# Staging of the table high parts during the hi/lo split: PSUM buffers in place of reused SBUF weight space, and the waits that went with it

A Trainium2 kernel in raw Bass, reviewed for correctness before it was run.

## The reference

~~~python
import numpy as np
import jax
import jax.numpy as jnp
def _softmax(x, axis=-1):
    return jax.nn.softmax(x, axis=axis)
def _gelu(x):
    return jax.nn.gelu(x, approximate=True)
def _silu(x):
    return jax.nn.silu(x)
def _sigmoid(x):
    return jax.nn.sigmoid(x)
def _layernorm(x, axis=-1, eps=1e-05):
    m = jnp.mean(x, axis=axis, keepdims=True)
    v = jnp.var(x, axis=axis, keepdims=True)
    return (x - m) / jnp.sqrt(v + eps)
def _scatter_add(tgt, idx, src, axis=0):
    return tgt.at[idx].add(src)
def _segment_sum(src, seg, n):
    return jax.ops.segment_sum(src, seg, n)
kernel_name = 'mk_dlrm_tower_d1_rec_r8_31a26a'
def setup_inputs(seed: int=0):
    np.random.seed(seed)
    _w = jnp.asarray
    def _rec_inputs():
        import jax
        import jax.numpy as jnp
        _tk = jax.random.key(seed)
        ids = jnp.stack([jax.random.randint(jax.random.fold_in(_tk, 200 + f), (2048,), 0, v, jnp.int32) for f, v in enumerate([12500, 12500, 1000, 1250, 12500, 12500, 1000, 1000, 1250, 12500, 1000, 125000, 12500, 12500, 1250, 12500, 1000, 12500, 1250, 1000, 1000, 1000, 1000, 1000, 1000, 1000])], axis=1)
        tbl_0 = 0.05 * jax.random.normal(jax.random.fold_in(_tk, 500 + 0), (12500, 128), jnp.float32)
        tbl_1 = 0.05 * jax.random.normal(jax.random.fold_in(_tk, 500 + 1), (12500, 128), jnp.float32)
        tbl_2 = 0.05 * jax.random.normal(jax.random.fold_in(_tk, 500 + 2), (1000, 128), jnp.float32)
        tbl_3 = 0.05 * jax.random.normal(jax.random.fold_in(_tk, 500 + 3), (1250, 128), jnp.float32)
        tbl_4 = 0.05 * jax.random.normal(jax.random.fold_in(_tk, 500 + 4), (12500, 128), jnp.float32)
        tbl_5 = 0.05 * jax.random.normal(jax.random.fold_in(_tk, 500 + 5), (12500, 128), jnp.float32)
        tbl_6 = 0.05 * jax.random.normal(jax.random.fold_in(_tk, 500 + 6), (1000, 128), jnp.float32)
        tbl_7 = 0.05 * jax.random.normal(jax.random.fold_in(_tk, 500 + 7), (1000, 128), jnp.float32)
        tbl_8 = 0.05 * jax.random.normal(jax.random.fold_in(_tk, 500 + 8), (1250, 128), jnp.float32)
        tbl_9 = 0.05 * jax.random.normal(jax.random.fold_in(_tk, 500 + 9), (12500, 128), jnp.float32)
        tbl_10 = 0.05 * jax.random.normal(jax.random.fold_in(_tk, 500 + 10), (1000, 128), jnp.float32)
        tbl_11 = 0.05 * jax.random.normal(jax.random.fold_in(_tk, 500 + 11), (125000, 128), jnp.float32)
        tbl_12 = 0.05 * jax.random.normal(jax.random.fold_in(_tk, 500 + 12), (12500, 128), jnp.float32)
        tbl_13 = 0.05 * jax.random.normal(jax.random.fold_in(_tk, 500 + 13), (12500, 128), jnp.float32)
        tbl_14 = 0.05 * jax.random.normal(jax.random.fold_in(_tk, 500 + 14), (1250, 128), jnp.float32)
        tbl_15 = 0.05 * jax.random.normal(jax.random.fold_in(_tk, 500 + 15), (12500, 128), jnp.float32)
        tbl_16 = 0.05 * jax.random.normal(jax.random.fold_in(_tk, 500 + 16), (1000, 128), jnp.float32)
        tbl_17 = 0.05 * jax.random.normal(jax.random.fold_in(_tk, 500 + 17), (12500, 128), jnp.float32)
        tbl_18 = 0.05 * jax.random.normal(jax.random.fold_in(_tk, 500 + 18), (1250, 128), jnp.float32)
        tbl_19 = 0.05 * jax.random.normal(jax.random.fold_in(_tk, 500 + 19), (1000, 128), jnp.float32)
        tbl_20 = 0.05 * jax.random.normal(jax.random.fold_in(_tk, 500 + 20), (1000, 128), jnp.float32)
        tbl_21 = 0.05 * jax.random.normal(jax.random.fold_in(_tk, 500 + 21), (1000, 128), jnp.float32)
        tbl_22 = 0.05 * jax.random.normal(jax.random.fold_in(_tk, 500 + 22), (1000, 128), jnp.float32)
        tbl_23 = 0.05 * jax.random.normal(jax.random.fold_in(_tk, 500 + 23), (1000, 128), jnp.float32)
        tbl_24 = 0.05 * jax.random.normal(jax.random.fold_in(_tk, 500 + 24), (1000, 128), jnp.float32)
        tbl_25 = 0.05 * jax.random.normal(jax.random.fold_in(_tk, 500 + 25), (1000, 128), jnp.float32)
        _rk = jax.random.fold_in(_tk, 7)
        r_dense = -0.000520686 + 1.00062 * jax.random.normal(jax.random.fold_in(_rk, 101), (2048, 128), jnp.float32)
        W_top1 = 0.0456912 * jax.random.normal(jax.random.fold_in(_tk, 801), (479, 512), jnp.float32)
        W_top2 = 0.0441942 * jax.random.normal(jax.random.fold_in(_tk, 802), (512, 256), jnp.float32)
        W_top3 = 0.0625 * jax.random.normal(jax.random.fold_in(_tk, 803), (256, 1), jnp.float32)
        b_top1 = jnp.zeros((512,), jnp.float32)
        b_top2 = jnp.zeros((256,), jnp.float32)
        return (r_dense, ids, tbl_0, tbl_1, tbl_2, tbl_3, tbl_4, tbl_5, tbl_6, tbl_7, tbl_8, tbl_9, tbl_10, tbl_11, tbl_12, tbl_13, tbl_14, tbl_15, tbl_16, tbl_17, tbl_18, tbl_19, tbl_20, tbl_21, tbl_22, tbl_23, tbl_24, tbl_25, W_top1, b_top1, W_top2, b_top2, W_top3)
    r_dense, ids, tbl_0, tbl_1, tbl_2, tbl_3, tbl_4, tbl_5, tbl_6, tbl_7, tbl_8, tbl_9, tbl_10, tbl_11, tbl_12, tbl_13, tbl_14, tbl_15, tbl_16, tbl_17, tbl_18, tbl_19, tbl_20, tbl_21, tbl_22, tbl_23, tbl_24, tbl_25, W_top1, b_top1, W_top2, b_top2, W_top3 = _rec_inputs()
    def _L0_rec_setup():
        import jax, jax.numpy as jnp
        import numpy as np
        B, NUM_EMBS, D = (2048, 26, 128)
        key = jax.random.key(seed)
        k1, k2 = jax.random.split(key)
        dense = jax.random.normal(k1, (B, D), dtype=jnp.float32)
        embs = jax.random.normal(k2, (B, NUM_EMBS, D), dtype=jnp.float32)
        return {'dense': dense, 'embs': embs}
    _L0_rec_all = _L0_rec_setup()
    _L0_rec_in = {k: v for k, v in _L0_rec_all.items() if k in ()}
    del _L0_rec_all
    return {'r_dense': r_dense, 'ids': ids, 'tbl_0': tbl_0, 'tbl_1': tbl_1, 'tbl_2': tbl_2, 'tbl_3': tbl_3, 'tbl_4': tbl_4, 'tbl_5': tbl_5, 'tbl_6': tbl_6, 'tbl_7': tbl_7, 'tbl_8': tbl_8, 'tbl_9': tbl_9, 'tbl_10': tbl_10, 'tbl_11': tbl_11, 'tbl_12': tbl_12, 'tbl_13': tbl_13, 'tbl_14': tbl_14, 'tbl_15': tbl_15, 'tbl_16': tbl_16, 'tbl_17': tbl_17, 'tbl_18': tbl_18, 'tbl_19': tbl_19, 'tbl_20': tbl_20, 'tbl_21': tbl_21, 'tbl_22': tbl_22, 'tbl_23': tbl_23, 'tbl_24': tbl_24, 'tbl_25': tbl_25, 'W_top1': W_top1, 'b_top1': b_top1, 'W_top2': W_top2, 'b_top2': b_top2, 'W_top3': W_top3}
def reference(r_dense, ids, tbl_0, tbl_1, tbl_2, tbl_3, tbl_4, tbl_5, tbl_6, tbl_7, tbl_8, tbl_9, tbl_10, tbl_11, tbl_12, tbl_13, tbl_14, tbl_15, tbl_16, tbl_17, tbl_18, tbl_19, tbl_20, tbl_21, tbl_22, tbl_23, tbl_24, tbl_25, W_top1, b_top1, W_top2, b_top2, W_top3):
    import jax
    import jax.numpy as jnp
    def _L0_rec_ref(dense, embs):
        import jax, jax.numpy as jnp
        import numpy as np
        B, NUM_EMBS, D = (2048, 26, 128)
        T = jnp.concatenate([dense[:, None, :], embs], axis=1)
        N = T.shape[1]
        Z = jnp.einsum('bnd,bmd->bnm', T, T)
        iu0, iu1 = jnp.triu_indices(N, k=1)
        return Z[:, iu0, iu1]
    e = jnp.stack([tbl_0[ids[:, 0]], tbl_1[ids[:, 1]], tbl_2[ids[:, 2]], tbl_3[ids[:, 3]], tbl_4[ids[:, 4]], tbl_5[ids[:, 5]], tbl_6[ids[:, 6]], tbl_7[ids[:, 7]], tbl_8[ids[:, 8]], tbl_9[ids[:, 9]], tbl_10[ids[:, 10]], tbl_11[ids[:, 11]], tbl_12[ids[:, 12]], tbl_13[ids[:, 13]], tbl_14[ids[:, 14]], tbl_15[ids[:, 15]], tbl_16[ids[:, 16]], tbl_17[ids[:, 17]], tbl_18[ids[:, 18]], tbl_19[ids[:, 19]], tbl_20[ids[:, 20]], tbl_21[ids[:, 21]], tbl_22[ids[:, 22]], tbl_23[ids[:, 23]], tbl_24[ids[:, 24]], tbl_25[ids[:, 25]]], axis=1)
    z = _L0_rec_ref(r_dense, e)
    z = z.reshape(z.shape[0], -1)
    h = jnp.concatenate([z, r_dense], axis=1)
    h = jnp.maximum(h @ W_top1 + b_top1, 0.0)
    h = jnp.maximum(h @ W_top2 + b_top2, 0.0)
    y = h @ W_top3
    return y
_drawn_inputs = setup_inputs
def setup_inputs(seed=0):
    import zlib
    import numpy as np
    out = dict(_drawn_inputs(seed))
    spreads = {'b_top1': (0.0, 0.1), 'b_top2': (0.0, 0.1)}
    factors = {}
    for name, (base, spread) in spreads.items():
        noise = np.random.default_rng([zlib.crc32(name.encode()), seed]).standard_normal(out[name].shape)
        drawn = base * np.exp(spread * noise) if base else spread * noise
        out[name] = jnp.asarray(drawn.astype(out[name].dtype))
    for name, factor in factors.items():
        out[name] = (out[name] * factor).astype(out[name].dtype)
    return out
~~~

## The kernel before

This version passed the check below.

Parts that the change does not touch are left out, as marked.

~~~python
from contextlib import ExitStack
import concourse.bass as bass
from concourse import mybir
F32 = mybir.dt.float32
F32R = mybir.dt.float32r
F16 = mybir.dt.float16
I32 = mybir.dt.int32
U32 = mybir.dt.uint32
ALU = mybir.AluOpType
ACT = mybir.ActivationFunctionType
P = 128
ONEHOT = 10
RING = 4
MAX_ROUND = 4
LOW_BITS = 12
BLOCKS = 4
def plan(table_rows):
    nt = len(table_rows)
    least = min(table_rows)
    small = [f for f in range(nt) if table_rows[f] == least]
    first = ONEHOT - 7
    onehot = sorted(small[-7:] + small[:first])
    runs = []
    for n in range(nt + 1):
        if n - 1 in onehot:
            continue
        if runs and runs[-1][-1] == n - 1 and len(runs[-1]) < MAX_ROUND:
            runs[-1].append(n)
        else:
            runs.append([n])
    return onehot, runs[1:] + runs[:1]
# ... lines 32 to 45 left out
def dlrm_tower(nc, r_dense, ids, tables, W1, b1, W2, b2, W3, out):
    B, NT = ids.shape
    D = r_dense.shape[1]
    F1, F2 = W1.shape[1], W2.shape[1]
    NV = NT + 1
    HALF = (NV - 1) // 2
    PAIRS = NV * HALF
    TILES = B // P
    UNITS = TILES // 2
    END = UNITS - 1
    Q = 2 * P
    NJ, NI = 4, P // 4
    PER = NI // BLOCKS
    F1C, F2C = F1 // P, F2 // P
    PC = -(-PAIRS // P)
    MC = NV // PC
    KP = MC * HALF
    K = ONEHOT
    LOOKS_FIRST = ((1, 0), (3, 2), (5, 4), (6, 7), (8,), (9,))
    LOOKS = ((0, 2), (4, 6), (7, 8), (9, 1), (3,), (5,))
    WHOLE = (1, 3, 5)
    IDS_PLACE = 7
    onehot, rounds = plan([t.shape[0] for t in tables])
    NR = len(rounds)
    flat = [n for r in rounds for n in r]
    place = {n: i for i, n in enumerate(flat)}
    dense_round = [r for r in range(NR) if 0 in rounds[r]][0]
    V = tables[onehot[0]].shape[0]
    CH = 8
    VP = V // CH
    VP16 = VP // 16 * 16
    assert VP * CH == V and VP <= P and V <= 2048 and D == P and F1C == 4 and F2C == 2 and K % 2 == 0
    assert NV % 2 == 1 and MC * PC == NV and KP <= P and 2 * PER * NV <= 512 and dense_round == NR - 1
    w1_pieces = pair_weight_pieces(NV, HALF, MC)
    STORED = 16 * NJ
    SHUFFLED = 16 * (PC + 1)
    WEIGHTS = 16 * (len(w1_pieces) + 5)
    dots = nc.dram_tensor("dots", (2, NV, NV, Q), F32, kind="Internal").ap()
    dots_last = nc.dram_tensor("dots_last", (2, NV, NV, P), F32, kind="Internal").ap()
    ids_rows = nc.dram_tensor("ids_rows", (UNITS, K, Q), F16, kind="Internal").ap()
    with ExitStack() as ctx:
        def sb(name, shape, dt):
            return ctx.enter_context(nc.sbuf_tensor(name, shape, dt))
        def psum(name, shape, dt):
            return ctx.enter_context(nc.psum_tensor(name, shape, dt))
        def sem(name):
            return ctx.enter_context(nc.semaphore(name))
        T = sb("T", [P, 3, P, NV], F32)
        tab_hi = sb("tab_hi", [P, K, CH, D], F32R)
        tab_lo = sb("tab_lo", [P, K, CH, D], F32R)
        hot = sb("hot", [P, 2, CH, Q], F32R)
        rows = sb("rows", [P, 2, len(flat), D], F32)
        gram = sb("gram", [P, 2, NV, Q // NJ], F32)
        pairs = sb("pairs", [P, 2, PC, Q], F32)
        dense = sb("dense", [P, 2, Q], F32)
        w1 = sb("w1", [P, PC + 1, F1], F32)
        w2 = sb("w2", [P, F1C, F2], F32)
        w3 = sb("w3", [P, F2C], F32)
        bias1 = sb("bias1", [P, F1C], F32)
        bias2 = sb("bias2", [P, F2C], F32)
        h1 = sb("h1", [P, F1C, Q], F32)
        h2 = sb("h2", [P, F2C, 2, P], F32)
        y = sb("y", [P, TILES], F32)
        ids_all = sb("ids_all", [P, TILES, NT], I32)
        ids_first = sb("ids_first", [P, NT], I32)
        ids_near = sb("ids_near", [P, 2, K, Q], F16)
        ident = sb("ident", [P, P], F32)
        minus_row = sb("minus_row", [P, 1], F32)
        spare = T[:, 2].rearrange("p q n -> p (q n)")
        ids_hot = spare[:, 2 * CH * D:2 * CH * D + K * (TILES - 1) + P]
        ident_half = spare[0:K, 5 * CH * D // 2:5 * CH * D // 2 + P * K // 2].bitcast(F16).rearrange("p (k o) -> p k o", k=K)
        ids_t = rows[:, 1, IDS_PLACE:].rearrange("p n d -> p (n d)").bitcast(F16)[0:K, 0:B]
        def table_at(region, first):
            return region[:, first:first + CH * D].rearrange("p (c d) -> p c d", c=CH)
        gram_flat = gram[:].rearrange("p s n q -> p (s n q)")
        raw_slots = [table_at(spare, 0), table_at(spare, CH * D), table_at(gram_flat, 2 * CH * D)]
        whole_raw = [table_at(w1[:].rearrange("p c f -> p (c f)"), 0), table_at(pairs[:].rearrange("p a c q -> p (a c q)"), 0),
                     table_at(h1[:].rearrange("p f q -> p (f q)"), 0)]
        in_turn = [k for k in range(K) if k not in WHOLE]
        raw = [whole_raw[WHOLE.index(k)] if k in WHOLE else raw_slots[in_turn.index(k) % 3] for k in range(K)]
        top = [table_at(gram_flat, 0), table_at(gram_flat, CH * D),
               table_at(w2[:].rearrange("p c f -> p (c f)"), 0)]
        look_ps = psum("look_ps", [P, RING, 512], F32)
        gram_ps = psum("gram_ps", [P, 2, 512], F32)
        mlp_ps = psum("mlp_ps", [P, 2, 2, Q], F32)
        ids_first_landed = sem("ids_first_landed")
        ids_landed = sem("ids_landed")
        dense_landed = [sem(f"dense_landed{l}") for l in range(2)]
        rows_landed = [[sem(f"rows_landed{l}_{r}") for r in range(NR)] for l in range(2)]
        ids_rows_stored = sem("ids_rows_stored")
        ids_near_landed = [sem(f"ids_near_landed{i}") for i in range(2)]
        raw_landed = [sem(f"raw_landed{k}") for k in range(K)]
        weights_landed = sem("weights_landed")
        dots_stored = sem("dots_stored")
        shuffled = [sem(f"shuffled{i}") for i in range(2)]
        dots_last_stored = [sem(f"dots_last_stored{l}") for l in range(2)]
        shuffled_last = [[sem(f"shuffled_last{l}_{c}") for c in range(PC)] for l in range(2)]
        stored = sem("stored")
        ident_zero = sem("ident_zero")
        ident_ready = sem("ident_ready")
        ident_half_ready = sem("ident_half_ready")
        minus_row_ready = sem("minus_row_ready")
        ids_hot_ready = sem("ids_hot_ready")
        ids_turned = sem("ids_turned")
        ids_t_ready = sem("ids_t_ready")
        ids_spread = sem("ids_spread")
        ids_relative = sem("ids_relative")
        top_ready = sem("top_ready")
        hi_ready = sem("hi_ready")
        lo_ready = sem("lo_ready")
        hot_ready = sem("hot_ready")
        hot_looked = sem("hot_looked")
        turned = sem("turned")
        look_free = sem("look_free")
        dense_ready = sem("dense_ready")
        gram_done = sem("gram_done")
        gram_free = sem("gram_free")
        l1_done = sem("l1_done")
        h1_ready = sem("h1_ready")
        l2_done = sem("l2_done")
        h2_ready = sem("h2_ready")
        l3_done = sem("l3_done")
        y_ready = sem("y_ready")
        ids_v = ids.rearrange("(p t) f -> p t f", p=P)
        dense_v = r_dense.rearrange("(p t) d -> p t d", p=P)
        def second(u):
            return 1 + u % 2
        def T_tile(u, l):
            return T[:, l * second(u)]
        def T_unit(u):
            return T[:, 0:second(u) + 1:second(u)]
        def looks(u):
            return LOOKS if u else LOOKS_FIRST
        looked_first = [k for g in LOOKS_FIRST for k in g]
        looked = [k for g in LOOKS for k in g]
        def look_count(u, k):
            return K * u + (looked if u else looked_first).index(k) + 1
        def split_count(k):
            return looked.index(k) + 1
        def first_half(u):
            return [("turn", u, 1, 0), ("turn", u, 1, 1), ("look", u + 1, 0), ("turn", u, 1, 2), ("look", u + 1, 1),
# ... lines 187 to 190 left out
        START = [("look", 0, 0), ("look", 0, 1), ("turn", 0, 0, 0), ("look", 0, 2), ("turn", 0, 0, 1),
# ... lines 192 to 197 left out
        use_of = {key: i for i, key in enumerate(order)}
        assert NR == 5 and K == 10 and len(use_of) == len(order) == UNITS * (len(LOOKS) + 2 * NR)
        def bank_of(key):
            return use_of[key] % RING
        def spread_bank(j):
            return [mlp_ps[:, 1].rearrange("p f q -> p (f q)"), gram_ps[:, 0], gram_ps[:, 1],
                    mlp_ps[:, 0].rearrange("p f q -> p (f q)"), look_ps[:, 3]][j]
        def ids_bank(g):
            return [mlp_ps[:, 1].rearrange("p f q -> p (f q)"), gram_ps[:, 0], gram_ps[:, 1],
                    mlp_ps[:, 0].rearrange("p f q -> p (f q)")][g]
        def l1_order(u):
            return (2, 3, 0, 1) if u == END - 1 else (0, 1, 2, 3)
        def last_l1(l, f):
            if l == 0:
                return look_ps[:, f // 2, f % 2 * P:(f % 2 + 1) * P]
            return [mlp_ps[:, 0, 0], mlp_ps[:, 1, 0], gram_ps[:, 0], gram_ps[:, 1]][f][:, 0:P]
        def last_l2(l, f):
            return look_ps[:, 2, f * P:(f + 1) * P] if l == 0 else look_ps[:, 2 + f, 0:P]
        def last_l3(l):
            return look_ps[:, l, 0:1]
# ... lines 218 to 236 left out
        def _(sp):
            def load_raw(k):
                if k not in WHOLE and in_turn.index(k) >= 3:
                    sp.wait_ge(lo_ready, in_turn.index(k) - 2)
                src = tables[onehot[k]].rearrange("(p c) d -> p c d", c=CH)
                sp.dma_start(raw[k][0:VP16], src[0:VP16]).then_inc(raw_landed[k], 16)
                sp.dma_start(raw[k][VP16:VP], src[VP16:VP]).then_inc(raw_landed[k], 16)
            def load_dense(u, l):
                t = 2 * u + l
# ... lines 246 to 262 left out
                    sp.dma_start(bias1[:], b1.rearrange("(c p) -> p c", p=P)).then_inc(weights_landed, 16)
                    sp.dma_start(bias2[:], b2.rearrange("(c p) -> p c", p=P)).then_inc(weights_landed, 16)
            def shuffle(u):
                if u >= 2:
                    sp.wait_ge(shuffled[u % 2], SHUFFLED * (u // 2))
                sp.wait_ge(gram_free, 2 * BLOCKS * (u + 1))
                for j in range(NJ):
                    sp.dma_start(*dots_store(dots[u % 2], j, 0, 2 * NI)).then_inc(dots_stored, 16)
                if u >= 2:
                    sp.wait_ge(l1_done, 2 * (u - 1))
                sp.wait_ge(dots_stored, STORED * (u + 1))
                for c in range(PC):
                    sp.dma_start(*pairs_load(dots[u % 2], c, pairs[0:KP, u % 2, c])).then_inc(shuffled[u % 2], 16)
                sp.dma_start(*far_load(dots[u % 2], pairs[0:KP, u % 2, PC - 1])).then_inc(shuffled[u % 2], 16)
            def shuffle_last(l, groups, chunks):
                sp.wait_ge(gram_free, BLOCKS * (2 * END + l + 1))
                for j in groups:
                    sp.dma_start(*dots_store(dots_last[l], j, l * NI, (l + 1) * NI)).then_inc(dots_last_stored[l], 16)
                if l == 0:
                    sp.wait_ge(l1_done, 2 * (END - 1))
                sp.wait_ge(dots_last_stored[l], STORED)
                for c in chunks:
                    sp.dma_start(*pairs_load(dots_last[l], c, last_pairs(l, c))).then_inc(shuffled_last[l][c], 16)
                if l == 0:
                    sp.dma_start(*far_load(dots_last[l], last_pairs(l, PC - 1))).then_inc(shuffled_last[l][PC - 1], 16)
            sp.dma_start(ids_first[:], ids_v[:, 0, :]).then_inc(ids_first_landed, 16)
            sp.dma_start(ids_all[:], ids_v).then_inc(ids_landed, 16)
            for k in range(6):
                load_raw(k)
            load_dense(0, 0)
            load_raw(6)
            load_small_weights()
            load_raw(7)
            sp.wait_ge(ids_t_ready, UNITS)
            sp.dma_start(ids_rows.rearrange("u k q -> k u q"), ids_t.rearrange("k (u q) -> k u q", u=UNITS)
                         ).then_inc(ids_rows_stored, 16)
            load_raw(8)
            sp.wait_ge(ids_rows_stored, 16)
            load_ids_near(1)
            load_raw(9)
            load_dense(0, 1)
            load_pair_weights(2)
            for u in range(END):
                load_dense(u + 1, 0)
                if u + 2 < UNITS:
                    load_ids_near(u + 2)
                load_dense(u + 1, 1)
                if u == 0:
                    sp.wait_ge(lo_ready, split_count(WHOLE[0]))
                    load_pair_weights(0)
                    sp.wait_ge(lo_ready, split_count(WHOLE[1]))
                shuffle(u)
                if u == 0:
                    load_pair_weights(1)
                    sp.wait_ge(hi_ready, K)
                    sp.wait_ge(lo_ready, K)
                    sp.dma_start(w2[:], W2.rearrange("(c p) f -> p c f", p=P)).then_inc(weights_landed, 16)
            shuffle_last(0, range(NJ), range(PC))
            shuffle_last(1, range(NJ // 2), range(0, PC, 2))
            sp.wait_ge(y_ready, UNITS + 1)
            sp.dma_start(out.rearrange("(p t) o -> p (t o)", p=P), y[:]).then_inc(stored, 16)
            sp.wait_ge(stored, 16)
        @block.gpsimd
        def _(pool):
            nc.gpsimd.memset(ident[:], 0.0).then_inc(ident_zero, 1)
            pool.wait_ge(ident_zero, 1)
            nc.gpsimd.affine_select(out=ident[:], in_=ident[:], compare_op=ALU.not_equal, fill=1.0, base=0,
                                    pattern=[[-1, P]], channel_multiplier=1).then_inc(ident_ready, 1)
            nc.gpsimd.iota(minus_row[:], pattern=[[0, 1]], base=0, channel_multiplier=-CH,
                           allow_small_or_imprecise_dtypes=True).then_inc(minus_row_ready, 1)
            def gather(t):
                if t == 0:
                    pool.wait_ge(ids_first_landed, 16)
                if t == 1:
                    pool.wait_ge(ids_landed, 16)
                index = ids_first if t == 0 else ids_all[:, t]
                for r in range(NR):
                    if t >= 2:
                        pool.wait_ge(turned, NR * (t - 2) + r + 1)
                    if t == 1 and r == 2:
                        pool.wait_ge(ids_rows_stored, 16)
                    for n in rounds[r]:
                        if n == 0:
                            continue
                        pool.indirect_dma_start(
                            rows[:, t % 2, place[n], :], None, tables[n - 1],
                            bass.IndirectOffsetOnAxis(ap=index[:, n - 1:n].bitcast(U32), axis=0),
                        ).then_inc(rows_landed[t % 2][r], 16)
            for t in range(TILES):
                gather(t)
        @block.vector
        def _(dve):
            def split(k):
                i = split_count(k) - 1
                lead = top[2 if k in WHOLE else i % 2]
                dve.wait_ge(raw_landed[k], 32)
                if k in WHOLE:
                    dve.wait_ge(hot_looked, look_count(0, k))
                    dve.wait_ge(hi_ready, i)
                    dve.wait_ge(lo_ready, i)
                elif i >= 2:
                    dve.wait_ge(hi_ready, i - 1)
                nc.vector.tensor_scalar(lead[:VP].bitcast(I32), raw[k][:VP].bitcast(I32), -(1 << LOW_BITS),
                                        None, ALU.bitwise_and).then_inc(top_ready, 1)
                dve.wait_ge(top_ready, i + 1)
                nc.vector.tensor_tensor(tab_lo[:VP, k], raw[k][:VP], lead[:VP], ALU.subtract).then_inc(lo_ready, 1)
            def compare(u, at):
                k = (looked if u else looked_first)[at]
                if u == 0:
                    dve.wait_ge(ids_relative, k // 2 * 2 + 2)
                else:
                    dve.wait_ge(ids_relative, K * (u + 1))
                if K * u + at >= 2:
                    dve.wait_ge(hot_looked, K * u + at - 1)
                for c in range(CH):
                    eq = nc.vector.tensor_scalar(hot[:VP, at % 2, c], ids_near[:VP, u % 2, k], float(c), None,
                                                 ALU.is_equal)
                eq.then_inc(hot_ready, 1)
            def dense_out(u, l):
                if u >= 2:
                    dve.wait_ge(l1_done, 2 * (u - 1))
                dve.wait_ge(look_free, use_of["turn", u, l, dense_round] + 1)
                if u == END:
                    dst = dense[:, u % 2, l * P:(l + 1) * P].rearrange("p (g s i) -> p g s i", g=2, s=2)
                else:
                    dst = dense[:, u % 2].rearrange("p (g s l i) -> p l g s i", g=2, s=2, l=2)[:, l]
                nc.vector.tensor_copy(dst, T_tile(u, l)[:, :, 0].rearrange("p (g i s) -> p g s i", g=2, s=2)
                                      ).then_inc(dense_ready, 1)
            def gram_out(u, l):
                if u == 0 and l == 0:
                    dve.wait_ge(hi_ready, len(in_turn))
                if u > 0 and l == 0:
                    dve.wait_ge(dots_stored, STORED * u)
                for b in range(BLOCKS):
                    dve.wait_ge(gram_done, BLOCKS * (2 * u + l) + b + 1)
                    first = l * NI + b * PER
                    nc.vector.tensor_copy(gram[:, :, :, first:first + PER],
                                          gram_ps[:, b % 2, 0:2 * PER * NV].rearrange("p (i s n) -> p s n i", s=2, n=NV)
                                          ).then_inc(gram_free, 1)
            nc.vector.memset(ids_hot[:, K * TILES:], 0.0).then_inc(ids_hot_ready, 1)
            dve.wait_ge(ident_ready, 1)
            nc.vector.tensor_copy(ident_half, ident[0:K, 0:K].rearrange("p (k o) -> p k o", o=1).to_broadcast([K, K, P])
                                  ).then_inc(ident_half_ready, 1)
            dve.wait_ge(ids_landed, 16)
            ids_hot_v = ids_hot[:, 0:K * TILES].rearrange("p (t k) -> p t k", k=K)
            nc.vector.tensor_copy(ids_hot_v[:, :, 0:1], ids_all[:, :, onehot[0]:onehot[0] + 1]).then_inc(ids_hot_ready, 1)
            nc.vector.tensor_copy(ids_hot_v[:, :, 1:3], ids_all[:, :, onehot[1]:onehot[2] + 1]).then_inc(ids_hot_ready, 1)
            nc.vector.tensor_copy(ids_hot_v[:, :, 3:], ids_all[:, :, onehot[3]:onehot[-1] + 1]).then_inc(ids_hot_ready, 1)
            compare(0, 0)
            split(looked_first[1])
            compare(0, 1)
            split(looked_first[3])
            compare(0, 2)
            compare(0, 3)
            split(looked_first[5])
            compare(0, 4)
            split(looked_first[6])
            compare(0, 5)
            for at in range(6, K):
                if at > 6:
                    split(looked_first[at])
                compare(0, at)
            compare(1, 0)
            dense_out(0, 0)
            compare(1, 1)
            for u in range(END):
                gram_out(u, 0)
                for at in range(2, 6):
                    compare(u + 1, at)
                dense_out(u, 1)
                if u == 0:
                    split(WHOLE[0])
                compare(u + 1, 6)
                if u > 0:
                    compare(u + 1, 7)
                gram_out(u, 1)
                if u == 0:
                    compare(u + 1, 7)
                    split(WHOLE[1])
                compare(u + 1, 8)
                if u == 0:
                    split(WHOLE[2])
                compare(u + 1, 9)
                if u + 2 < UNITS:
                    compare(u + 2, 0)
                dense_out(u + 1, 0)
                if u + 2 < UNITS:
                    compare(u + 2, 1)
            gram_out(END, 0)
            dense_out(END, 1)
            gram_out(END, 1)
        @block.scalar
        def _(act):
            def hi_out(k):
                i = split_count(k) - 1
                act.wait_ge(top_ready, i + 1)
                nc.scalar.copy(tab_hi[:VP, k], top[2 if k in WHOLE else i % 2][:VP]).then_inc(hi_ready, 1)
            def spread_out(j):
                act.wait_ge(ids_spread, j + 1)
                nc.scalar.activation(ids_near[:VP, 0, 2 * j:2 * j + 2], spread_bank(j)[:VP].rearrange(
                    "p (k q) -> p k q", k=2), ACT.Identity, bias=minus_row[:VP]).then_inc(ids_relative, 2)
            def make_relative(u):
                act.wait_ge(ids_near_landed[u % 2], 16 * ((u + 1) // 2))
                nc.scalar.activation(ids_near[:VP, u % 2], ids_near[:VP, u % 2], ACT.Identity,
                                     bias=minus_row[:VP]).then_inc(ids_relative, K)
            def look_out(u, g):
                if g == 0 and u > 0:
                    act.wait_ge(gram_done, BLOCKS * (2 * u - 1))
                ks = sorted(looks(u)[g])
                act.wait_ge(hot_looked, max(look_count(u, k) for k in ks))
                n0 = onehot[ks[0]] + 1
                src = look_ps[:, bank_of(("look", u, g))]
                if len(ks) == 1:
                    nc.scalar.copy(T_unit(u)[:, :, :, n0], src[:, 0:Q].rearrange("p (l q) -> p l q", l=2)
                                   ).then_inc(look_free, 1)
                else:
                    n1 = onehot[ks[1]] + 1
                    nc.scalar.copy(T_unit(u)[:, :, :, n0:n1 + 1:n1 - n0].rearrange("p l q n -> p n l q"),
                                   src.rearrange("p (n l q) -> p n l q", n=2, l=2)).then_inc(look_free, 1)
            def turn_out(u, l, r):
                n, cnt = rounds[r][0], len(rounds[r])
                act.wait_ge(turned, NR * (2 * u + l) + r + 1)
                if r == dense_round and u > 0:
                    act.wait_ge(dense_ready, 2 * u - 1 + l)
                nc.scalar.copy(T_tile(u, l)[:, :, n:n + cnt].rearrange("p q n -> p n q"),
                               look_ps[:, bank_of(("turn", u, l, r)), 0:cnt * P].rearrange("p (n q) -> p n q", n=cnt)
                               ).then_inc(look_free, 1)
            def h1_out(u, half):
                if u == 0 and half == 0:
                    act.wait_ge(weights_landed, WEIGHTS)
                act.wait_ge(l1_done, 2 * u + half + 1)
                if u > 0 and half == 0:
                    act.wait_ge(l2_done, u)
                for f in l1_order(u)[half * F1C // 2:(half + 1) * F1C // 2]:
                    nc.scalar.activation(h1[:, f], mlp_ps[:, f // 2, f % 2], ACT.Relu, bias=bias1[:, f:f + 1]
                                         ).then_inc(h1_ready, 1)
            def h2_out(u):
                act.wait_ge(l2_done, u + 1)
                if u > 0:
                    act.wait_ge(l3_done, u)
                for f in range(F2C):
                    for g in range(2):
                        relu = nc.scalar.activation(h2[:, f, :, g * 64:(g + 1) * 64].rearrange("p l (i s) -> p s l i", s=2),
                                                    mlp_ps[:, 0, f, g * P:(g + 1) * P].rearrange(
                                                        "p (s l i) -> p s l i", s=2, l=2),
                                                    ACT.Relu, bias=bias2[:, f:f + 1])
                    relu.then_inc(h2_ready, 1)
            def y_out(u):
                act.wait_ge(l3_done, u + 1)
                nc.scalar.copy(y[:, 2 * u:2 * u + 2], mlp_ps[:, 1, 0, 0:2]).then_inc(y_ready, 1)
            def last_h1_out(l):
                for step in range(F1C if l else F1C // 2):
                    act.wait_ge(l1_done, 2 * END + 2 * l + step + 1)
                    for f in ([step] if l else [2 * step, 2 * step + 1]):
                        nc.scalar.activation(h1[:, f, l * P:(l + 1) * P], last_l1(l, f), ACT.Relu,
                                             bias=bias1[:, f:f + 1]).then_inc(h1_ready, 1)
            def last_h2_out(l):
                for f in range(F2C):
                    act.wait_ge(l2_done, UNITS + (f + 1 if l else 0))
                    nc.scalar.activation(h2[:, f, l].rearrange("p (g i s) -> p g s i", g=2, s=2),
                                         last_l2(l, f).rearrange("p (g s i) -> p g s i", g=2, s=2),
                                         ACT.Relu, bias=bias2[:, f:f + 1]).then_inc(h2_ready, 1)
            def last_y_out(l):
                act.wait_ge(l3_done, UNITS + l)
                nc.scalar.copy(y[:, TILES - 2 + l:TILES - 1 + l], last_l3(l)).then_inc(y_ready, 1)
            def last_store(groups):
                act.wait_ge(gram_free, BLOCKS * TILES)
# ... lines 530 to 536 left out
            act.wait_ge(ids_turned, 1)
            nc.scalar.copy(ids_t[:, 0:Q], mlp_ps[0:K, 0, 0]).then_inc(ids_t_ready, 1)
            act.wait_ge(minus_row_ready, 1)
            for j in range(K // 2):
# ... lines 541 to 544 left out
            for g in range(4):
                cnt = min(2, UNITS - 1 - 2 * g)
                act.wait_ge(ids_turned, g + 2)
                nc.scalar.copy(ids_t[:, (2 * g + 1) * Q:(2 * g + 1 + cnt) * Q], ids_bank(g)[0:K, 0:cnt * Q]
                               ).then_inc(ids_t_ready, cnt)
            look_out(0, 1)
            turn_out(0, 0, 0)
# ... lines 552 to 565 left out
            for u in range(END):
# ... lines 567 to 577 left out
                if u == 0:
                    hi_out(WHOLE[0])
                look_out(u + 1, 2)
                turn_out(u + 1, 0, 0)
                if u > 0:
                    h1_out(u - 1, 0)
                    h1_out(u - 1, 1)
                if u + 2 < UNITS:
                    make_relative(u + 2)
                turn_out(u + 1, 0, 1)
                look_out(u + 1, 3)
                if u == 0:
                    hi_out(WHOLE[1])
                turn_out(u + 1, 0, 2)
                turn_out(u + 1, 0, 3)
                if u == 0:
                    hi_out(WHOLE[2])
                look_out(u + 1, 4)
                turn_out(u + 1, 0, 4)
# ... lines 597 to 617 left out
        def _(pe):
# ... lines 619 to 622 left out
            def look(u, g):
                bank = take_bank(("look", u, g))
                for k in looks(u)[g]:
                    at, slot = sorted(looks(u)[g]).index(k), (look_count(u, k) - 1) % 2
                    dst = look_ps[:, bank, at * Q:(at + 1) * Q]
                    pe.wait_ge(hot_ready, look_count(u, k))
                    if u == 0 and k in WHOLE:
                        pe.wait_ge(raw_landed[k], 32)
                        for c in range(CH):
                            mm = pe.matmul(dst, raw[k][:VP, c], hot[:VP, slot, c].bitcast(F32),
                                           start=(c == 0), stop=(c == CH - 1))
                        mm.then_inc(hot_looked, 1)
                        continue
                    if u <= 1:
                        pe.wait_ge(hi_ready, split_count(k))
                        pe.wait_ge(lo_ready, split_count(k))
                    for c in range(CH):
                        for half, w in enumerate((tab_hi, tab_lo)):
                            mm = pe.matmul(dst, w[:VP, k, c], hot[:VP, slot, c],
                                           start=(c == 0 and half == 0), stop=(c == CH - 1 and half == 1))
                    mm.then_inc(hot_looked, 1)
            def turn(u, l, r):
# ... lines 645 to 651 left out
            def products(u, l, b):
# ... lines 653 to 660 left out
                for i in range(b * PER, (b + 1) * PER):
                    for g in range(2):
                        at = (i - b * PER) * 2 * NV
                        mm = pe.matmul(gram_ps[64 * g:64 * g + 2 * NV, b % 2, at:at + 2 * NV], src[:, g, i],
                                       src[:, g, i], start=True, stop=True)
                mm.then_inc(gram_done, 1)
            def layer1(u, first, end):
                for i in range(first, end):
                    f, c = l1_order(u)[i // (PC + 1)], i % (PC + 1)
                    if i == 0:
# ... lines 671 to 673 left out
                        pe.wait_ge(dense_ready, 2 * u + 2)
                    if u > 0 and c == 0 and f == 0:
                        pe.wait_ge(h2_ready, F2C * u)
                    if u > 0 and c == 0 and f == 2:
                        pe.wait_ge(y_ready, u if u < END - 1 else u - 1)
                    kk = P if c == PC else KP
                    rhs = dense[:, u % 2] if c == PC else pairs[:kk, u % 2, c]
                    mm = pe.matmul(mlp_ps[:, f * 2 // F1C, f % 2], w1[:kk, c, f * P:(f + 1) * P], rhs,
                                   start=(c == 0), stop=(c == PC))
                    if c == PC and f % 2 == 1:
                        mm.then_inc(l1_done, 1)
            def layer2(u, first, end):
                for i in range(first, end):
                    f, c = i // F1C, i % F1C
                    if i == 0:
                        pe.wait_ge(h1_ready, F1C * (u + 1))
                    mm = pe.matmul(mlp_ps[:, 0, f], w2[:, c, f * P:(f + 1) * P], h1[:, c],
                                   start=(c == 0), stop=(c == F1C - 1))
                    if i == F2C * F1C - 1:
                        mm.then_inc(l2_done, 1)
            def layer3(u):
# ... lines 695 to 697 left out
                for l in range(2):
                    for c in range(F2C):
                        mm = pe.matmul(mlp_ps[:, 1, 0, l:l + 1], h2[:, c, l], w3[:, c:c + 1],
                                       start=(c == 0), stop=(c == F2C - 1))
                mm.then_inc(l3_done, 1)
            def last_layer1(l):
                def product(f, c, first):
                    if c == PC:
                        rhs, kk = dense[:, END % 2, l * P:(l + 1) * P], P
                    else:
                        pe.wait_ge(shuffled_last[l][c], 32 if c == PC - 1 else 16)
                        rhs, kk = pairs[:KP, END % 2, c, l * P:(l + 1) * P], KP
                    return pe.matmul(last_l1(l, f), w1[:kk, c, f * P:(f + 1) * P], rhs,
# ... lines 711 to 726 left out
            def last_layer2(l):
                for f in range(F2C):
                    for c in range(F1C):
                        if f == 0:
                            pe.wait_ge(h1_ready, F1C * (END + l) + c + 1)
                        mm = pe.matmul(last_l2(l, f), w2[:, c, f * P:(f + 1) * P], h1[:, c, l * P:(l + 1) * P],
                                       start=(c == 0), stop=(c == F1C - 1))
                    if l == 1 or f == F2C - 1:
# ... lines 735 to 744 left out
            for t in range(2):
                mm = turn_ids(t, mlp_ps[:, 0, 0, t * P:(t + 1) * P])
            mm.then_inc(ids_turned, 1)
            pe.wait_ge(ident_half_ready, 1)
            pe.wait_ge(ids_t_ready, 1)
            for k in range(K):
                mm = pe.matmul(spread_bank(k // 2)[:, k % 2 * Q:(k % 2 + 1) * Q], ident_half[:, k], ids_t[:, 0:Q],
# ... lines 752 to 770 left out
            look(0, 5)
            pe.wait_ge(ids_t_ready, UNITS)
            for u in range(END):
                turn(u, 1, 0)
# ... lines 775 to 819 left out
            last_layer3(0)
            pe.wait_ge(y_ready, UNITS)
            pe.wait_ge(gram_free, BLOCKS * TILES)
            last_layer1(1)
            last_layer2(1)
            last_layer3(1)
_INS = ['r_dense', 'ids'] + [f'tbl_{i}' for i in range(26)] + ['W_top1', 'b_top1', 'W_top2', 'b_top2', 'W_top3']
def kernel(**inputs):
# ... lines 828 to 833 left out
    for name in _INS:
        a = _np.ascontiguousarray(inputs[name])
        arrays[f"in_{name}_dram"] = a
        args.append(nc.dram_tensor(f"in_{name}_dram", a.shape, _mybir.dt.from_np(a.dtype), kind="ExternalInput").ap())
    out = nc.dram_tensor("out_0_dram", (inputs['r_dense'].shape[0], 1), _mybir.dt.float32, kind="ExternalOutput").ap()
# ... lines 839 to 842 left out
~~~

## The change

Each one-hot table is split into a masked high part and a remainder. The masked part is staged in a scratch buffer that ScalarE copies to `tab_hi` and VectorE subtracts from the raw table. The change keeps the first two stagings in `gram` and puts the other eight in `mlp_ps` and `gram_ps`, which are idle between the id transposes and the first products. `w2` is then no longer scratch, so its load drops its waits on `hi_ready` and `lo_ready`, and ScalarE reads most of its copies from PSUM.

~~~diff
--- before.py
+++ after.py
@@ -122,13 +122,16 @@
         whole_raw = [table_at(w1[:].rearrange("p c f -> p (c f)"), 0), table_at(pairs[:].rearrange("p a c q -> p (a c q)"), 0),
                      table_at(h1[:].rearrange("p f q -> p (f q)"), 0)]
         in_turn = [k for k in range(K) if k not in WHOLE]
         raw = [whole_raw[WHOLE.index(k)] if k in WHOLE else raw_slots[in_turn.index(k) % 3] for k in range(K)]
-        top = [table_at(gram_flat, 0), table_at(gram_flat, CH * D),
-               table_at(w2[:].rearrange("p c f -> p (c f)"), 0)]
         look_ps = psum("look_ps", [P, RING, 512], F32)
         gram_ps = psum("gram_ps", [P, 2, 512], F32)
         mlp_ps = psum("mlp_ps", [P, 2, 2, Q], F32)
+        top_psum = [table_at(t[:].rearrange(form), 0)
+                    for t, form in ((mlp_ps, "p b f q -> p (b f q)"), (gram_ps, "p b f -> p (b f)"))]
+        def top(k):
+            i = in_turn.index(k) if k not in WHOLE else 0
+            return table_at(gram_flat, i * CH * D) if k not in WHOLE and i < 2 else top_psum[i % 2]
         ids_first_landed = sem("ids_first_landed")
         ids_landed = sem("ids_landed")
         dense_landed = [sem(f"dense_landed{l}") for l in range(2)]
         rows_landed = [[sem(f"rows_landed{l}_{r}") for r in range(NR)] for l in range(2)]
@@ -313,10 +316,8 @@
                     sp.wait_ge(lo_ready, split_count(WHOLE[1]))
                 shuffle(u)
                 if u == 0:
                     load_pair_weights(1)
-                    sp.wait_ge(hi_ready, K)
-                    sp.wait_ge(lo_ready, K)
                     sp.dma_start(w2[:], W2.rearrange("(c p) f -> p c f", p=P)).then_inc(weights_landed, 16)
             shuffle_last(0, range(NJ), range(PC))
             shuffle_last(1, range(NJ // 2), range(0, PC, 2))
             sp.wait_ge(y_ready, UNITS + 1)
@@ -353,10 +354,12 @@
         @block.vector
         def _(dve):
             def split(k):
                 i = split_count(k) - 1
-                lead = top[2 if k in WHOLE else i % 2]
+                lead = top(k)
                 dve.wait_ge(raw_landed[k], 32)
+                if i == 2:
+                    dve.wait_ge(ids_t_ready, UNITS)
                 if k in WHOLE:
                     dve.wait_ge(hot_looked, look_count(0, k))
                     dve.wait_ge(hi_ready, i)
                     dve.wait_ge(lo_ready, i)
@@ -455,9 +458,9 @@
         def _(act):
             def hi_out(k):
                 i = split_count(k) - 1
                 act.wait_ge(top_ready, i + 1)
-                nc.scalar.copy(tab_hi[:VP, k], top[2 if k in WHOLE else i % 2][:VP]).then_inc(hi_ready, 1)
+                nc.scalar.copy(tab_hi[:VP, k], top(k)[:VP]).then_inc(hi_ready, 1)
             def spread_out(j):
                 act.wait_ge(ids_spread, j + 1)
                 nc.scalar.activation(ids_near[:VP, 0, 2 * j:2 * j + 2], spread_bank(j)[:VP].rearrange(
                     "p (k q) -> p k q", k=2), ACT.Identity, bias=minus_row[:VP]).then_inc(ids_relative, 2)
~~~

## The check

The check is the build for the chip, then a run in the instruction-level simulator with its race detector on. The run must end, and the outputs must be finite and agree with the reference within bounds. The ways it can end:

A. it passes
B. a data race: two accesses to the same memory (SBUF, PSUM or DRAM) that nothing orders, a PSUM bank conflict among them
C. a semaphore race: a wait that different increments can meet, or an increment or clear that is not ordered with a wait and can change what the wait sees
D. deadlock or hang: instructions wait on each other for ever, whether the build finds the cycle, the simulator stops, or the run times out
E. NaN or inf turns up in an output or on the way
F. wrong values: finite, but they differ from the reference by more than the check allows
G. a read of memory that was never written or still holds another tile's data, or an access out of bounds
H. the build refuses the kernel: no space, an operand or instruction that the hardware rules do not allow, or a check of the builder such as low-precision accumulation
I. the chip stops the program with an error

## The review, before the run

**Slots.** `in_turn` is [0,2,4,6,7,8,9], and its indices equal `split_count(k) - 1`. Tables 0 and 2 stage in `gram`; 4, 7 and 9 in `mlp_ps`; 6 and 8 in `gram_ps`; the `WHOLE` tables 1, 3 and 5 in `mlp_ps`. A staging is 8·128 fp32, exactly the two banks of either tensor.

**Entry into PSUM.** The id transposes and spreads use these banks first. `if i == 2: dve.wait_ge(ids_t_ready, UNITS)` covers them: increments are 1+2+2+2+1 = 8, and ScalarE runs its spread copies before the last id copies. Later splits follow on the same queue. Safe.

**Reuse between splits.** For i ≥ 2, `dve.wait_ge(hi_ready, i - 1)` means copy i−2 is done before its slot is rewritten. For example, i=4 waits for 3 and i=6 waits for 5. `WHOLE` splits wait for all earlier copies and subtractions. Safe.

**Exit from PSUM.** `products(0, ...)` writes `gram_ps` after `look(0, 5)`, which waits for `hi_ready` and `lo_ready` at 7; the last `gram_ps` staging is number 6. `layer1(0)` writes `mlp_ps`. ScalarE's `h1_out(u - 1, 0)` sits in trip u, so `layer1(0)` should follow `look(1, 5)`, which waits for both counts at 10. The layer placement is partly in omitted lines but fits.

**Removed waits.** `w2` no longer holds a staging, so its load needs neither wait. They also ordered `h1_out(0)` after the subtraction that reads `raw[5]` in `h1`. ScalarE still gets that order from `look_out(1, 5)` through `hot_looked`, because TensorE waited for `lo_ready` 10 first. `pairs` and `w1` keep their own `lo_ready` waits.

**Deadlock.** `split(4)` now needs all the id copies. Those need `look(0, 0)`, splits 0 and 2, and the TensorE id transposes. ScalarE places them before `look_out(0, 1)`. If the transposes precede `look(0, 2)` on TensorE, no cycle exists. SP reaches its own `ids_t_ready` wait needing only `lo_ready` 2. The omitted TensorE lines leave a small risk.

**Operands.** VectorE writes int32 words to PSUM, a legal width. The subtraction takes one PSUM input and one SBUF input. Masking and subtraction are unchanged, so numerics hold.

**Least trusted place: the two readers of one staging.** After the mask increments `top_ready`, VectorE does `dve.wait_ge(top_ready, i + 1)` and then `tensor_tensor(tab_lo[:VP, k], raw[k][:VP], lead[:VP], ALU.subtract)`. ScalarE does `act.wait_ge(top_ready, i + 1)` and then `nc.scalar.copy(tab_hi[:VP, k], top(k)[:VP])`. Both are released by the same increment and read the same 125 partitions of the same two banks. Nothing orders the copy and the subtraction against each other.

In SBUF this was harmless sharing. In PSUM, the Trainium skill, "PSUM — Partial Sum Buffer", says two engines in one bank and 32-partition quadrant at once collide, and that a ScalarE read against a VectorE read counts, returning wrong data with an error. Each instruction streams 1024 elements per partition, about a microsecond, so the overlap is wide. It occurs for k=4 first and for all eight PSUM stagings.

The rest of the kernel keeps a PSUM bank to one engine at a time: `l1_done` fires per bank, and only VectorE reads `gram_ps` after products. A subtraction that waited for `hi_ready` ≥ i+1 would close the gap. A detector that asks for at least one write would let the pair through, which is the main argument for a pass.

Chances: A 0.36, B 0.53, C 0.01, D 0.04, E 0.01, F 0.01, G 0.01, H 0.02, I 0.01.

Forecast: B

## The result

The version failed with a data race.

~~~text
PsumBankConflict: PSUM bank conflict (core 0): Activation READ(mlp_ps) and the earlier DVE READ(mlp_ps) both use PSUM bank 6, partitions 0-31, and nothing orders them: the earlier instruction is DVE instruction #43 and engine Activation is only synchronized with DVE instructions through #42. Two engines may not access one 2048-byte PSUM bank within the same 32-partition quadrant at the same time, reads included and whether or not their bytes overlap (here partitions 0-124 on DVE and 0-124 on Activation): the bank is one single-ported RAM per partition and the hardware does not arbitrate. On trn2 the NEFF runs to completion and NRT reports TRAINIUM_NC_ERROR_TYPE_PSUM_COLLISION (NRT_EXEC_COMPLETED_WITH_ERR, code 1004), a colliding read can return corrupted data and a colliding Activation or DVE write is mostly dropped; measured for every pairing of a PE write, an Activation read or write and a DVE read or write in one block, clean across quadrants and across banks. Order the two with a semaphore wait, or put them on different banks. (neuron-cc's scheduler fences such pairs, in a pass concourse does not run; Tile serializes the accesses to each PSUM bank.)
Prior Instruction I-1195 : DVE TensorTensor wait:S[top_ready]>=3 out=[dt.float32r@tab_lo_set+4096:[[10240, 125], [1, 1024]]] in=[dt.float32@gram_set+2048:[[3456, 125], [1, 1024]], dt.float32@mlp_ps_set:[[1024, 125], [1, 1024]]] op=AluOpType.subtract  update:S[lo_ready]++1
Current Instruction I-2211 : ACT TensorCopy wait:S[top_ready]>=3 out=[dt.float32r@tab_hi_set+4096:[[10240, 125], [1, 1024]]] in=[dt.float32@mlp_ps_set:[[1024, 125], [1, 1024]]]  update:S[hi_ready]++1
~~~

## The repair

A later version passed the same check. Against the failing version:

~~~diff
--- before.py
+++ after.py
@@ -347,34 +347,37 @@
                             continue
                         pool.indirect_dma_start(
                             rows[:, t % 2, place[n], :], None, tables[n - 1],
                             bass.IndirectOffsetOnAxis(ap=index[:, n - 1:n].bitcast(U32), axis=0),
                         ).then_inc(rows_landed[t % 2][r], 16)
             for t in range(TILES):
                 gather(t)
         @block.vector
         def _(dve):
-            def split(k):
+            def lead(k):
                 i = split_count(k) - 1
-                lead = top(k)
                 dve.wait_ge(raw_landed[k], 32)
                 if i == 2:
                     dve.wait_ge(ids_t_ready, UNITS)
                 if k in WHOLE:
                     dve.wait_ge(hot_looked, look_count(0, k))
                     dve.wait_ge(hi_ready, i)
                     dve.wait_ge(lo_ready, i)
                 elif i >= 2:
                     dve.wait_ge(hi_ready, i - 1)
-                nc.vector.tensor_scalar(lead[:VP].bitcast(I32), raw[k][:VP].bitcast(I32), -(1 << LOW_BITS),
+                nc.vector.tensor_scalar(top(k)[:VP].bitcast(I32), raw[k][:VP].bitcast(I32), -(1 << LOW_BITS),
                                         None, ALU.bitwise_and).then_inc(top_ready, 1)
+            def rest(k):
+                i = split_count(k) - 1
                 dve.wait_ge(top_ready, i + 1)
-                nc.vector.tensor_tensor(tab_lo[:VP, k], raw[k][:VP], lead[:VP], ALU.subtract).then_inc(lo_ready, 1)
+                if i >= 2:
+                    dve.wait_ge(hi_ready, i + 1)
+                nc.vector.tensor_tensor(tab_lo[:VP, k], raw[k][:VP], top(k)[:VP], ALU.subtract).then_inc(lo_ready, 1)
             def compare(u, at):
                 k = (looked if u else looked_first)[at]
                 if u == 0:
                     dve.wait_ge(ids_relative, k // 2 * 2 + 2)
                 else:
                     dve.wait_ge(ids_relative, K * (u + 1))
                 if K * u + at >= 2:
                     dve.wait_ge(hot_looked, K * u + at - 1)
                 for c in range(CH):
@@ -406,52 +409,67 @@
             dve.wait_ge(ident_ready, 1)
             nc.vector.tensor_copy(ident_half, ident[0:K, 0:K].rearrange("p (k o) -> p k o", o=1).to_broadcast([K, K, P])
                                   ).then_inc(ident_half_ready, 1)
             dve.wait_ge(ids_landed, 16)
             ids_hot_v = ids_hot[:, 0:K * TILES].rearrange("p (t k) -> p t k", k=K)
             nc.vector.tensor_copy(ids_hot_v[:, :, 0:1], ids_all[:, :, onehot[0]:onehot[0] + 1]).then_inc(ids_hot_ready, 1)
             nc.vector.tensor_copy(ids_hot_v[:, :, 1:3], ids_all[:, :, onehot[1]:onehot[2] + 1]).then_inc(ids_hot_ready, 1)
             nc.vector.tensor_copy(ids_hot_v[:, :, 3:], ids_all[:, :, onehot[3]:onehot[-1] + 1]).then_inc(ids_hot_ready, 1)
             compare(0, 0)
-            split(looked_first[1])
+            lead(0)
+            rest(0)
             compare(0, 1)
-            split(looked_first[3])
+            lead(2)
+            rest(2)
             compare(0, 2)
+            lead(4)
             compare(0, 3)
-            split(looked_first[5])
+            rest(4)
+            lead(6)
             compare(0, 4)
-            split(looked_first[6])
+            rest(6)
             compare(0, 5)
-            for at in range(6, K):
-                if at > 6:
-                    split(looked_first[at])
-                compare(0, at)
+            lead(7)
+            compare(0, 6)
+            rest(7)
+            lead(8)
+            compare(0, 7)
+            rest(8)
+            lead(9)
+            compare(0, 8)
+            rest(9)
+            compare(0, 9)
             compare(1, 0)
             dense_out(0, 0)
             compare(1, 1)
             for u in range(END):
                 gram_out(u, 0)
                 for at in range(2, 6):
                     compare(u + 1, at)
                 dense_out(u, 1)
                 if u == 0:
-                    split(WHOLE[0])
+                    lead(WHOLE[0])
                 compare(u + 1, 6)
+                if u == 0:
+                    rest(WHOLE[0])
                 if u > 0:
                     compare(u + 1, 7)
                 gram_out(u, 1)
                 if u == 0:
+                    lead(WHOLE[1])
                     compare(u + 1, 7)
-                    split(WHOLE[1])
+                    rest(WHOLE[1])
                 compare(u + 1, 8)
                 if u == 0:
-                    split(WHOLE[2])
+                    lead(WHOLE[2])
                 compare(u + 1, 9)
+                if u == 0:
+                    rest(WHOLE[2])
                 if u + 2 < UNITS:
                     compare(u + 2, 0)
                 dense_out(u + 1, 0)
                 if u + 2 < UNITS:
                     compare(u + 2, 1)
             gram_out(END, 0)
             dense_out(END, 1)
             gram_out(END, 1)
         @block.scalar
@@ -544,25 +562,25 @@
                 spread_out(j)
             hi_out(0)
             look_out(0, 0)
             hi_out(2)
             for g in range(4):
                 cnt = min(2, UNITS - 1 - 2 * g)
                 act.wait_ge(ids_turned, g + 2)
                 nc.scalar.copy(ids_t[:, (2 * g + 1) * Q:(2 * g + 1 + cnt) * Q], ids_bank(g)[0:K, 0:cnt * Q]
                                ).then_inc(ids_t_ready, cnt)
+            hi_out(4)
             look_out(0, 1)
             turn_out(0, 0, 0)
-            hi_out(4)
             hi_out(6)
             look_out(0, 2)
+            hi_out(7)
             turn_out(0, 0, 1)
-            hi_out(7)
             make_relative(1)
             hi_out(8)
             look_out(0, 3)
             turn_out(0, 0, 2)
             hi_out(9)
             look_out(0, 4)
             turn_out(0, 0, 3)
             turn_out(0, 0, 4)
             look_out(0, 5)
@@ -582,21 +600,21 @@
                     hi_out(WHOLE[0])
                 look_out(u + 1, 2)
                 turn_out(u + 1, 0, 0)
                 if u > 0:
                     h1_out(u - 1, 0)
                     h1_out(u - 1, 1)
                 if u + 2 < UNITS:
                     make_relative(u + 2)
                 turn_out(u + 1, 0, 1)
+                if u == 0:
+                    hi_out(WHOLE[1])
                 look_out(u + 1, 3)
-                if u == 0:
-                    hi_out(WHOLE[1])
                 turn_out(u + 1, 0, 2)
                 turn_out(u + 1, 0, 3)
                 if u == 0:
                     hi_out(WHOLE[2])
                 look_out(u + 1, 4)
                 turn_out(u + 1, 0, 4)
                 look_out(u + 1, 5)
             turn_out(END, 1, 0)
             turn_out(END, 1, 1)
~~~

## Which parts matter

Each of these was run through the same check:

- only the part of the repair at lines 368 to 371 (from `nc.vector.tensor_scalar(lead[:VP].bitcast(I32), raw[k][:VP].bitcast(I3`) of the failing version: deadlocked ("DeadlockException: Deadlock detected! / simulate(): machine quiescent with 50 timeline(s) still parked — deadlock: /   core 0 I-1178: parked on SemWait { wait: SyncWait { sync_type: semaphore, id: 153, ant_name: Some("hot_looked"), wait_mode: sem_ge_imm, wait_value: Some(2), wait_reg: None }, receive_overhead_ns: 7 }")
- only the part of the repair at lines 553 to 594 (from `look_out(0, 1)`) of the failing version: failed with a data race, as before
- the repair without its part at lines 553 to 594 (from `look_out(0, 1)`) of the failing version: passed the check

## Why

**The fault.** `split(k)` on VectorE writes the masked table into `top(k)` and increments `top_ready`. Two instructions wait for that one increment. VectorE runs `dve.wait_ge(top_ready, i + 1)` and then `nc.vector.tensor_tensor(tab_lo[:VP, k], raw[k][:VP], lead[:VP], ALU.subtract)`. ScalarE runs `act.wait_ge(top_ready, i + 1)` and then `nc.scalar.copy(tab_hi[:VP, k], top(k)[:VP])`. Both read the same staging, and no semaphore orders one read against the other.

The passing version had the same pair of unordered reads, but its stagings were in SBUF (`gram` and `w2`). The change moves eight of the ten stagings to PSUM with `top_psum[i % 2]`, where two engines may not use one bank and quadrant at the same time, even for two reads.

**Matching the message.** `looked` is 0, 2, 4, 6, 7, 8, 9, 1, 3, 5, so `top_ready>=3` is i = 2, table k = 4. The output offset agrees: 4·8·128 = 4096. Tables 0 and 2 stage in `gram`, so k = 4 is the first to use PSUM, in `top_psum[0]`, which is `mlp_ps`. With four banks of `look_ps` and two of `gram_ps` before it, `mlp_ps` begins at bank 6. VP = 125 gives partitions 0-124. The mask is the VectorE instruction just before the subtraction, and its increment is what ScalarE waited for. So ScalarE is synchronized through #42 and not with #43.

**The cure.** The line that orders the pair is in `rest(k)`: `if i >= 2:` and `dve.wait_ge(hi_ready, i + 1)`, before the subtraction. In the lines printed, `hi_ready` is incremented only by the copies, in the same table order, so i + 1 means that this table's copy has ended. The sequence becomes mask, copy, subtract. This is a real order for all eight PSUM stagings, not a silenced check. The first two stagings in the split order, those of tables 0 and 2, stay in SBUF and need no wait.

**What the part runs decide.**
- The reordered `hi_out` calls on ScalarE (lines 553 to 594) alone fail with the race as before, and the repair without them passes. So they are neither enough for the cure nor needed for it.
- Lines 368 to 371 alone deadlock, but this does not condemn the wait. That part ends `split` after the mask and moves the subtraction into `rest`, which nothing calls, so `lo_ready` is never incremented. On TensorE, `look(0, 0)` takes table 1 from `raw`, raises `hot_looked` to 1, then stops at `pe.wait_ge(lo_ready, split_count(k))` for table 0. In VectorE's order, `compare(0, 3)` comes after `split(0)` and `split(2)`, and waits for `hot_looked` 2; on ScalarE, `look_out(0, 0)` waits for 2 as well. Both wait on TensorE, which waits for an increment that no call issues. The message does not say which of the two is I-1178.

**Smallest repair, not run.** Keep `split` whole and put `if i >= 2: dve.wait_ge(hi_ready, i + 1)` before the subtraction. The separation into `lead` and `rest` lets a `compare` run while ScalarE copies, which looks like overlap rather than correctness. No run separates it from the wait. Some ScalarE and TensorE lines of the first trip are left out, so the absence of a cycle in this smaller form is not fully established.

The dropped waits before the `w2` load and the added `ids_t_ready` wait stay in the repair, which passes.

## On a chip

It can do harm on a chip whenever the two reads overlap in time, and nothing in the code keeps them apart. The Trainium skill, "PSUM — Partial Sum Buffer", reports that a ScalarE read and a VectorE read overlapping on one bank and quadrant raised the collision error in every measured execute and mostly returned wrong data. The tool message names the same error and says that a colliding read can return corrupted data; this kernel itself was not run on a chip.

## The review in hindsight

The review was right in letter and place. The deciding step was to ask who reads one staging after the mask: "Both are released by the same increment and read the same 125 partitions of the same two banks." It then applied the PSUM rule that reads against reads count, and named k=4 as the first table to collide. The message shows that pair, `top_ready>=3` on both sides. Its proposed remedy, a subtraction that waits for `hi_ready` ≥ i+1, is the wait in the repair.

Its other closed points held in the passing repair: the `ids_t_ready` wait is still there, and the waits before the `w2` load are still gone.

The 0.36 left for a pass rested mainly on a detector that needs at least one write. That doubt concerned the check, not the kernel, and the rule it had just quoted names reads against reads. One sentence of the trace is too broad: "only VectorE reads `gram_ps` after products" overlooks `last_h1_out(1)`, where ScalarE reads `gram_ps` through `last_l1(1, f)`. TensorE waits for all of `gram_free` before `last_layer1(1)`, so VectorE's reads are over by then and the forecast is not affected.

## What to carry to other kernels

When a scratch buffer moves from SBUF to PSUM, list its readers as well as its writers. Two engines released by the same semaphore increment may share an SBUF buffer for reading, but in PSUM they need an order by bank and 32-partition quadrant. Make one reader wait for the other's completion increment, and check that the increments come in the same order as the waits count them. When part of a repair deadlocks by itself, see whether that part leaves a producer uncalled before blaming its new wait.
